# A change to a kernel

A Trainium2 kernel in raw Bass. Each change is traced through the code before it is run; then its result is given, and at the end why.

## The inputs

From the reference program:

~~~python
kernel_name = 'mk_gnn_resnorm_d2_gnn_r8_a79f28'
~~~

The reference program's inputs, by name, type and shape:

~~~text
x: float32 [12500, 64]
src: int32 [200000]
dst: int32 [200000]
edge_attr_16: float32 [200000, 16]
edge_attr_32: float32 [200000, 32]
L0_gnn_W_node: float32 [64, 64]
L0_gnn_W_edge: float32 [16, 4]
L0_gnn_attn_src: float32 [4, 16]
L0_gnn_attn_dst: float32 [4, 16]
L0_gnn_ln_gamma: float32 [64]
L0_gnn_ln_beta: float32 [64]
L1_gnn_W1: float32 [160, 128]
L1_gnn_b1: float32 [128]
L1_gnn_W2: float32 [128, 64]
L1_gnn_b2: float32 [64]
L1_gnn_Wn: float32 [64, 64]
L1_gnn_bn: float32 [64]
~~~

## The kernel

This version passes the check below. Parts that the changes do not touch are left out, as marked.

~~~python
from contextlib import ExitStack
import concourse.bass as bass
from concourse import mybir
F32 = mybir.dt.float32
BF16 = mybir.dt.bfloat16
I32 = mybir.dt.int32
ALU = mybir.AluOpType
ACT = mybir.ActivationFunctionType
AX = mybir.AxisListType
P = 128
N, E = 12500, 200000
D, H, HD = 64, 4, 16
F16, F32E = 16, 32
HID = 128
RECV = HID + D
SLOPE, EPS_SOFTMAX, EPS_LN = 0.2, 1e-8, 1e-5
LANE = 1568
NE = P * LANE
NB = 100
NP = P * NB
NC = 10
QUADS = [(0, 4), (4, 8), (8, NC)]
NPC = NC // 2
NK = NB // NC
REAL_Q = N // NB
ROW = D + 2 * H
ZCOL, MCOL = D, D + H
C0 = 32
K0 = LANE // C0
RING0 = 4
G0E = P // F16
C1 = 8
K1 = LANE // C1
RING1 = 4
G1E = P // F32E
WEIGHT_DMAS_0, WEIGHT_DMAS_1 = 4 + 2 * H + P // F16, P // F32E + 12
ZERO_COLS = 2048
NOWHERE = 1 << 20
def build(nc, x, xT2, src, dst, e16g, e32g, W_node, W_nodeT, W_edge, attn_src, attn_dst, gamma, beta,
          W1, b1, W2, b2, Wn, bn, out):
    table0 = nc.dram_tensor("table0", (NP, ROW), F32).ap()
    dst_term = nc.dram_tensor("dst_term", (NE, H), F32).ap()
    rows0 = nc.dram_tensor("rows0", (NE, ROW), F32).ap()
    table1s = nc.dram_tensor("table1s", (NP, HID), F32).ap()
    table1d = nc.dram_tensor("table1d", (NP, HID), F32).ap()
    recv_term = nc.dram_tensor("recv_term", (NE, HID), F32).ap()
    rows1 = nc.dram_tensor("rows1", (NE, HID), F32).ap()
    table0_q = table0.rearrange("(q b) c -> q b c", b=NB)
# ... lines 49 to 57 left out
    with ExitStack() as ctx:
        ctx.enter_context(nc.allow_non_contiguous_dma(reason="one column of the small tables: a few elements"))
        def sb(name, shape, dt=F32):
            return ctx.enter_context(nc.sbuf_tensor(name, shape, dt))
        def sem(name):
            return ctx.enter_context(nc.semaphore(name))
        ps = ctx.enter_context(nc.psum_tensor("ps", [P, 8, 512], F32))
        src_idx = sb("src_idx", [P, LANE], I32)
        same = sb("same", [P, LANE])
        node_wide = sb("node_wide", [P, NB * D])
        iota_q = sb("iota_q", [P, NC, P])
        below = sb("below", [P, NC, P])
        carry_sel = sb("carry_sel", [P, NC, P])
        zeros = sb("zeros", [P, ZERO_COLS])
# ... lines 72 to 76 left out
        w0 = sb("w0", [P, 2 * ROW])
        acat = sb("acat", [D, 2 * H])
        wnT2 = sb("wnT2", [D, 2 * D])
        we_bd = sb("we_bd", [P, G0E * H])
        w1e_bd = sb("w1e_bd", [P, G1E * HID])
        w1n = sb("w1n", [P, 2, 2 * HID + D])
        bias_row = sb("bias_row", [1, RECV])
        w2 = sb("w2", [HID, D])
        row_bc = sb("row_bc", [P, 3, D])
        a_dst = sb("a_dst", [P, NB, H])
        node_id = sb("node_id", [P, NB])
        node_half = sb("node_half", [P, NB])
        lane_of = sb("lane_of", [P, NB])
        upto = sb("upto", [P, NB + 1])
# ... lines 91 to 93 left out
        tmp_nb = sb("tmp_nb", [P, NB])
# ... lines 95 to 101 left out
        lows = sb("lows", [P, NK + 2])
        eps = sb("eps", [P, 1])
        scrap = sb("scrap", [P, 64])
# ... lines 105 to 107 left out
        ix = [sb(f"ix{s}", [P, C0], I32) for s in range(4)]
# ... lines 109 to 112 left out
        def part(arena, at, *shape):
            size = 1
            for s in shape:
                size *= s
            flat = arena[:, at:at + size]
            if len(shape) == 1:
                return flat
            if len(shape) == 2:
                return flat.rearrange("p (a b) -> p a b", b=shape[1])
            return flat.rearrange("p (a b c) -> p a b c", b=shape[1], c=shape[2])
        G0 = [part(edge_arena, s * C0 * ROW, C0, ROW) for s in range(RING0)]
# ... lines 124 to 131 left out
        node_arena = sb("node_arena", [P, 13120])
        dst_i = part(node_arena, 0, LANE).bitcast(I32)
        LW = LANE + 2
# ... lines 135 to 139 left out
        at = 3 * LANE + LW
        onehot = [part(node_arena, at + r * NC * P // 2, NC * P // 2).bitcast(BF16).rearrange(
            "p (b q) -> p b q", q=P) for r in range(2)]
        at += NC * P
        tab0 = [part(node_arena, at + r * 6 * ROW, 6, ROW) for r in range(2)]
        RG0 = [part(node_arena, r * NC * ROW, NC, ROW) for r in range(2)]
        xc = [part(node_arena, 1440 + r * NC * D, NC, D) for r in range(2)]
        hc = [part(node_arena, 2720 + r * NC * ROW, NC, ROW) for r in range(2)]
# ... lines 148 to 152 left out
        x1T = [part(node_arena, 11200 + j * P, P) for j in range(2)]
# ... lines 154 to 168 left out
        fin = [part(node_arena, 2560 + r * NC * D, NC, D) for r in range(2)]
        PAIRS = NB // 2
        weights_in, weights1_in = sem("weights_in"), sem("weights1_in")
        xT_in, dst_in, nexts_in, src_in, wraps_in = sem("xT_in"), sem("dst_in"), sem("nexts_in"), sem("src_in"), sem("wraps_in")
        cleared, consts = sem("cleared"), sem("consts")
        fused_mm, fused_in = sem("fused_mm"), sem("fused_in")
        tab_mm, tab_out, tab_stored = sem("tab_mm"), sem("tab_out"), sem("tab_stored")
        tab_st = [sem("tab_st0"), sem("tab_st1")]
        ends_ready, dvc = sem("ends_ready"), sem("dvc")
        onehot_ready = sem("onehot_ready")
        row_ready = [sem("row_ready0"), sem("row_ready1")]
        row_free = [sem("row_free0"), sem("row_free1")]
        upto_ready, nodes_ready = sem("upto_ready"), sem("nodes_ready")
# ... lines 182 to 184 left out
        terms_scattered, terms_in, lane_terms_in, terms_ready = sem("terms_scattered"), sem("terms_in"), sem("lane_terms_in"), sem("terms_ready")
        ix0_ready = sem("ix0_ready")
        gathered0 = [sem(f"gathered0_{s}") for s in range(RING0)]
# ... lines 188 to 192 left out
        rows0_stored = [sem("rows0_stored0"), sem("rows0_stored1")]
# ... lines 194 to 201 left out
        x1_ready, x1T_mm, x1T_ready, send_mm, recv_mm = sem("x1_ready"), sem("x1T_mm"), sem("x1T_ready"), sem("send_mm"), sem("recv_mm")
        pss_out, pds_out = sem("pss_out"), sem("pds_out")
        start_ix_ready = sem("start_ix_ready")
        pss_stored, pds_stored, pds_scattered = [sem("pss_st0"), sem("pss_st1")], [sem("pds_st0"), sem("pds_st1")], [sem("pds_sc0"), sem("pds_sc1")]
# ... lines 206 to 213 left out
        rows1_stored = [sem(f"rows1_stored{s}") for s in range(RING1)]
# ... lines 215 to 218 left out
        fin_stored = [sem("fin_stored0"), sem("fin_stored1")]
        block = ctx.enter_context(nc.Block())
        TABG = [min(3, PAIRS - 3 * g) for g in range((PAIRS + 2) // 3)]
        COLS = [(c, min(512, LANE + 1 - c)) for c in range(0, LANE + 1, 512)]
        @block.sync
        def _(sp):
            sp.wait_ge(cleared, 1)
            small = [(wnT2[:, 0:D], W_nodeT), (wnT2[:, D:2 * D], W_nodeT),
                     (w0[0:D, 0:D], W_node), (w0[D:2 * D, ROW:ROW + D], W_node)]
            small += [(acat[HD * h:HD * h + HD, h:h + 1], attn_src[h, :].rearrange("(d a) -> d a", a=1)) for h in range(H)]
            small += [(acat[HD * h:HD * h + HD, H + h:H + h + 1], attn_dst[h, :].rearrange("(d a) -> d a", a=1)) for h in range(H)]
            small += [(we_bd[F16 * j:F16 * j + F16, H * j:H * j + H], W_edge) for j in range(G0E)]
            for a, b in small:
                sp.dma_start(a, b).then_inc(weights_in, 16)
            assert len(small) == WEIGHT_DMAS_0
            for i, s in enumerate([*rows0_stored, *pss_stored, *pds_stored, *fin_stored, *rows1_stored]):
                sp.dma_start(scrap[:, 4 * i:4 * i + 4], zeros[:, 0:4]).then_inc(s, 16)
            sp.dma_start(node_wide[:, :], xT2).then_inc(xT_in, 16)
            sp.dma_start(dst_i, dst).then_inc(dst_in, 16)
            sp.dma_start(ends_i[0:P - 1, 1:2], dst[1:P, 0:1]).then_inc(nexts_in, 16)
            sp.dma_start(ends_i[1:P, 2:3], dst[0:P - 1, LANE - 1:LANE]).then_inc(nexts_in, 16)
            sp.dma_start(src_idx[:, :], src).then_inc(src_in, 16)
            for k in range(3):
                w = min(ZERO_COLS, LANE * H - k * ZERO_COLS)
                sp.dma_start(dst_term_p[:, k * ZERO_COLS:k * ZERO_COLS + w], zeros[:, 0:w]).then_inc(terms_zeroed, 16)
            sp.dma_start(dst_term_p[:, 3 * ZERO_COLS:LANE * H], zeros[:, 0:LANE * H - 3 * ZERO_COLS]).then_inc(terms_zeroed, 16)
            for g, m in enumerate(TABG):
                sp.wait_ge(tab_out, g + 1)
                sp.dma_start(table0_q[:, 6 * g:6 * g + 2 * m, :], tab0[g % 2][:, 0:2 * m, :]).then_inc(tab_st[g % 2], 16)
            later = [(w1e_bd[F32E * j:F32E * j + F32E, HID * j:HID * j + HID], W1[2 * D:2 * D + F32E, :]) for j in range(G1E)]
            for j in range(2):
                later += [(w1n[D * j:D * j + D, j, 0:HID], W1[0:D, :]), (w1n[D * j:D * j + D, j, HID:2 * HID], W1[D:2 * D, :]),
                          (w1n[D * j:D * j + D, j, 2 * HID:2 * HID + D], Wn)]
            later += [(w2[:, :], W2), (bias_row[:, 0:HID], b1.unsqueeze(0)), (bias_row[:, HID:RECV], bn.unsqueeze(0))]
            later += [(row_bc[:, i, :], v.partition_broadcast(P)) for i, v in enumerate((gamma, beta, b2))]
            for a, b in later:
                sp.dma_start(a, b).then_inc(weights1_in, 16)
            assert len(later) == WEIGHT_DMAS_1
            for c in range(2):
                sp.dma_start(edge_terms[c][:, :, :], e16g[:, 4 * c:4 * c + 4, :]).then_inc(e16_in[c], 16)
            sp.wait_ge(upto_ready, 1)
            sp.dma_start(upto[1:P, 0:1], upto[0:P - 1, NB:NB + 1]).then_inc(wraps_in, 16)
            sp.wait_ge(terms_scattered, 16 * NB)
            sp.dma_start(node_wide[:, 0:LANE * H], dst_term_p).then_inc(terms_in, 16)
            def chunk0(c, slot, it):
                par = slot % 2
                for z in range(2):
                    sp.dma_start(recv_flat[:, bass.ds(c * (2 * ZERO_COLS) + z * ZERO_COLS, ZERO_COLS)],
                                 zeros[:, :]).then_inc(recv_zeroed, 16)
                sp.wait_ge(edge_mm, c + 1)
                if not (isinstance(c, int) and c + 2 >= K0):
                    sp.dma_start(edge_terms[par][:, :, :], e16g[:, bass.ds(c * 4 + 8, 4), :]).then_inc(e16_in[par], 16)
                sp.wait_ge(rows0_ready, c + 2)
                sp.dma_start(rows0_p[:, bass.ds(c * C0, C0), :], R0[par]).then_inc(rows0_stored[par], 16)
# ... lines 273 to 282 left out
            def tables(k, r):
                sp.wait_ge(pss_out, k * NPC + (NPC + 2))
                sp.dma_start(table1s_q[:, bass.ds(k * NC, NC), :], PSs[r]).then_inc(pss_stored[r], 16)
                sp.wait_ge(pds_out, k * NPC + (NPC + 2))
                sp.dma_start(table1d_q[:, bass.ds(k * NC, NC), :], PDs[r]).then_inc(pds_stored[r], 16)
            def node_rows(k, r):
                sp.wait_ge(node0_used, k + 1)
                sp.dma_start(xc[r], x_q[:, bass.ds(k * NC + 2 * NC, NC), :]).then_inc(xh_in[r], 16)
                sp.dma_start(hc[r], table0_q[:, bass.ds(k * NC + 2 * NC, NC), :]).then_inc(xh_in[r], 16)
# ... lines 292 to 307 left out
            def chunk1(c, s, loads):
                if loads:
                    sp.wait_ge(edge1_mm, c + 1)
                    sp.dma_start(edge_terms[s][:, 0:2, :], e32g[:, bass.ds(c * 2 + 2 * RING1, 2), :]).then_inc(e32_in[s], 16)
                    sp.wait_ge(recv_used, c + 2)
                    sp.dma_start(X1[s], recv_p[:, bass.ds(c * C1 + RING1 * C1, C1), :]).then_inc(recv_in[s], 16)
                sp.wait_ge(rows1_ready, c + 2)
                sp.dma_start(rows1_p[:, bass.ds(c * C1, C1), :], H1[s]).then_inc(rows1_stored[s], 16)
# ... lines 316 to 320 left out
            def store_out(k, r):
                sp.wait_ge(fin_ready, k + 1)
                sp.dma_start(out_q[:, bass.ds(k * NC, NC), :], fin[r][0:REAL_Q]).then_inc(fin_stored[r], 16)
            with sp.Fori(0, NK // 2) as it:
                for r in range(2):
                    store_out(it * 2 + r, r)
            for r in range(2):
                sp.wait_ge(fin_stored[r], 16 * (NK // 2 + 1))
            sp.wait_ge(terms_zeroed, 64)
            sp.wait_ge(recv_zeroed, 32 * K0)
            for r in range(2):
                sp.wait_ge(pss_stored[r], 16 * (NK // 2 + 1))
                sp.wait_ge(pds_stored[r], 16 * (NK // 2 + 1))
        @block.gpsimd
        def _(pool):
            for a in (w0, we_bd, acat, w1e_bd, w1n):
                pool.memset(a[:], 0.0)
            pool.memset(zeros[:, :], 0.0)
            pool.memset(upto[0:1, 0:1], 0.0)
            pool.memset(ends_i[:, 1:2], 2 * NP)
            pool.memset(ends_i[:, 2:3], -1).then_inc(cleared, 1)
            pool.memset(ones[:, :], 1.0)
            pool.memset(ident[:, :], 0.0)
            pool.memset(eps[:, :], EPS_LN).then_inc(cleared, 1)
            pool.wait_ge(cleared, 2)
            pool.affine_select(out=ident[:, :], in_=ident[:, :], compare_op=ALU.not_equal, fill=1.0, base=0,
                               pattern=[[-1, P]], channel_multiplier=1)
# ... lines 348 to 356 left out
            for r in range(2):
                pool.dma_start(scrap[:, 56 + 4 * r:60 + 4 * r], zeros[:, 0:4]).then_inc(pds_scattered[r], 16)
            gather_turn = pool.alloc_register("gather_turn")
            free_turn = pool.alloc_register("free_turn")
            out_turn = pool.alloc_register("out_turn")
            def gather0(slot):
                for u in range(C0):
                    pool.indirect_dma_start(G0[slot][:, u, :], None, table0,
                                            bass.IndirectOffsetOnAxis(ap=ix[slot][:, u:u + 1], axis=0)).then_inc(gathered0[slot], 16)
            for r in range(2):
                pool.wait_ge(tab_st[r], 16 * (len(TABG) // 2 + (len(TABG) % 2) * (1 - r)))
            for slot in range(RING0):
                pool.wait_ge(ix0_ready, slot + 1)
                gather0(slot)
            pool.wait_ge(nodes_ready, 1)
            pool.indirect_dma_start(lane_rows[:, :], None, table0,
                                    bass.IndirectOffsetOnAxis(ap=ends_i[:, 0:1], axis=0)).then_inc(lane_terms_in, 16)
            pool.wait_ge(terms_zeroed, 64)
            for b in range(NB):
                pool.indirect_dma_start(dst_term, bass.IndirectOffsetOnAxis(ap=start_idx[:, b:b + 1], axis=0),
                                        a_dst[:, b, :], None, bounds_check=NE - 1, oob_is_err=False).then_inc(terms_scattered, 16)
            pool.reg_mov(gather_turn, RING0 + 1)
            pool.reg_mov(free_turn, 2)
            with pool.Fori(0, (K0 - 1) // RING0 - 1) as it:
                for slot in range(RING0):
                    pool.wait_ge(nodes_ready, 1)
                    pool.wait_ge(ix0_ready, gather_turn)
                    pool.wait_ge(rows0_ready, free_turn)
                    pool.reg_add(gather_turn, gather_turn, 1)
                    pool.reg_add(free_turn, free_turn, 1)
                    gather0(slot)
            pool.wait_ge(ix0_ready, K0)
            pool.wait_ge(rows0_ready, K0 - 3)
            gather0(0)
            def gather_last(r, rows, RG, done):
                for b in range(NC):
                    pool.indirect_dma_start(RG[r][:, b, :], None, rows,
                                            bass.IndirectOffsetOnAxis(ap=end_ix[r][:, b:b + 1], axis=0)).then_inc(done[r], 16)
            def scatter_first(r):
                for b in range(NC):
                    pool.indirect_dma_start(recv_term, bass.IndirectOffsetOnAxis(ap=start_ix[r][:, b:b + 1], axis=0),
                                            PDs[r][:, b, :], None, bounds_check=NE - 1, oob_is_err=False).then_inc(pds_scattered[r], 16)
# ... lines 399 to 427 left out
            def gather1(slot):
                for u in range(C1):
                    pool.indirect_dma_start(G1[slot][:, u, :], None, table1s,
                                            bass.IndirectOffsetOnAxis(ap=ix[slot][:, u:u + 1], axis=0)).then_inc(gathered1[slot], 16)
# ... lines 432 to 455 left out
            with pool.Fori(0, NK // 2 - 1) as it:
                for r in range(2):
                    pool.wait_ge(nodes_ready, 1)
                    pool.wait_ge(end1_ix_ready, gather_turn)
                    pool.reg_add(gather_turn, gather_turn, 1)
                    gather_last(r, rows1, RG1, rg1_in)
        @block.tensor
        def _(pe):
            def mm(out_, lhsT, rhs, start=True, stop=True):
                return pe.matmul(out_, lhsT, rhs, start=start, stop=stop)
            pe.wait_ge(weights_in, 16 * WEIGHT_DMAS_0)
            mm(ps[:, 7, 0:2 * H], wnT2[:, :], acat[:, :]).then_inc(fused_mm, 1)
            pe.wait_ge(xT_in, 16)
            pe.wait_ge(fused_in, 1)
            for g, m in enumerate(TABG):
                if g >= 4:
                    pe.wait_ge(tab_out, g - 3)
                for j in range(m):
                    pair = 3 * g + j
                    last = mm(ps[:, g % 4, j * 2 * ROW:(j + 1) * 2 * ROW], node_wide[:, pair * P:pair * P + P], w0[:, :])
                last.then_inc(tab_mm, 1)
            pe.wait_ge(seg_mm, 1)
            mm(ps[:, 7, 128:256], ones[:, :], below[:, 0, :]).then_inc(fused_mm, 1)
            pe.wait_ge(seg_mm, 2)
            pe.transpose(ps[:, 7, 256:384], same_seg[:, :], ident[:, :]).then_inc(fused_mm, 1)
            pe.wait_ge(seg_mm, 3)
            pe.wait_ge(tab_out, len(TABG))
            with pe.Fori(0, NK // 2) as it:
                for r in range(2):
                    pe.wait_ge(onehot_ready, it * 2 + (r + 1))
                    for b in range(NC):
                        pe.wait_ge(row_free[b % 2], it * NC + (r * NC // 2 + b // 2 + 1))
                        for c, w in COLS:
                            o = ps[:, 4 * (b % 2) + c // 512, 0:w]
# ... lines 490 to 494 left out
            def scores(c, par, it2):
                pe.wait_ge(e16_in[par], it2 * 16 + 16)
                pe.wait_ge(edge_mm_free, c + 1)
                for g in range(4):
                    last = mm(ps[:, par, 32 * g:32 * g + 32], edge_terms[par][:, g, :], we_bd[:, :])
                last.then_inc(edge_mm, 1)
# ... lines 501 to 519 left out
            def carry(k):
                pe.wait_ge(sel_ready, k + 1)
                pe.wait_ge(cc_ready, k + 1)
                for b in range(NC):
                    last = mm(ps[:, b // 5, (b % 5) * ROW:(b % 5 + 1) * ROW], carry_sel[:, b, :], carry0[:, :])
                last.then_inc(carried, 1)
            def project(k, r, next_carry):
                def turned(g):
                    pe.transpose(ps[:, 2 + (r + g) % 2, 0:P], x1c[r][:, 2 * g:2 * g + 2, :].rearrange("p a b -> p (a b)"),
                                 ident[:, :]).then_inc(x1T_mm, 1)
                pe.wait_ge(x1_ready, k + 1)
                turned(0)
                for g in range(NPC):
                    turn = (r + g) % 2
                    if g + 1 < NPC:
                        turned(g + 1)
                    pe.wait_ge(x1T_ready, k * NPC + (g + 1))
                    pe.wait_ge(pss_out, k * NPC + (g + 1))
                    for j in range(2):
                        last = mm(ps[:, 4 + turn, j * HID:(j + 1) * HID], x1T[turn], w1n[:, j, 0:HID])
                    last.then_inc(send_mm, 1)
                    pe.wait_ge(pds_out, k * NPC + (g + 1))
                    for j in range(2):
                        o = ps[:, 6 + turn, j * RECV:(j + 1) * RECV]
                        mm(o, x1T[turn], w1n[:, j, HID:HID + RECV], True, False)
                        last = mm(o, ones[0:1, :], bias_row[:, :], False, True)
                    last.then_inc(recv_mm, 1)
                    if g == 2 and next_carry:
                        carry(k + 2)
# ... lines 549 to 559 left out
            def edge1(c, s, it):
                pe.wait_ge(e32_in[s], it * 16 + 16)
                pe.wait_ge(pre_ready, c + 1)
                for g in range(2):
                    last = mm(ps[:, 2 * s + g, :], edge_terms[s][:, g, :], w1e_bd[:, :])
                last.then_inc(edge1_mm, 1)
# ... lines 566 to 594 left out
        def _(act):
            def ix_copy(slot, cols, width, ready):
                act.activation(ix[slot][:, 0:width], src_idx[:, cols], ACT.Copy).then_inc(ready, 1)
# ... lines 598 to 610 left out
            def turn0(c, slot, copies):
                act.wait_ge(expo_ready, c + 1)
                act.activation(wq[:, :, :], expo[:, :, :], ACT.Exp).then_inc(wq_ready, 1)
                if copies:
                    ix_copy(slot, bass.ds(c * C0 + RING0 * C0, C0), C0, ix0_ready)
# ... lines 616 to 623 left out
            act.activation(big_c, big_b, ACT.Exp).then_inc(carry_exp, 1)
            def root(turn, variance, std):
                act.wait_ge(variance, turn + 1)
                act.activation(rstd, var, ACT.Sqrt, bias=eps[:, 0:1], scale=1.0 / D).then_inc(std, 1)
            def carries_out(k):
                act.wait_ge(carried, k + 1)
                act.wait_ge(cc_free, k + 1)
                act.activation(cc.rearrange("p (a b) c -> p a (b c)", a=2), ps[:, 0:2, 0:5 * ROW], ACT.Copy).then_inc(cc_ready, 1)
            def project(k, r, pairs):
                for g in pairs:
                    turn = (r + g) % 2
                    pair = slice(2 * g, 2 * g + 2)
                    act.wait_ge(x1T_mm, k * NPC + (g + 1 + NPC))
                    act.activation(x1T[turn], ps[:, 2 + turn, 0:P], ACT.Copy).then_inc(x1T_ready, 1)
                    act.wait_ge(send_mm, k * NPC + (g + 1))
                    act.activation(PSs[r][:, pair, :].rearrange("p b f -> p (b f)"), ps[:, 4 + turn, 0:2 * HID],
                                   ACT.Copy).then_inc(pss_out, 1)
                    bank = ps[:, 6 + turn, 0:2 * RECV].rearrange("p (b f) -> p b f", f=RECV)
                    act.wait_ge(recv_mm, k * NPC + (g + 1))
                    act.activation(PDs[r][:, pair, :], bank[:, :, 0:HID], ACT.Copy)
                    act.activation(node_wide[:, bass.ds(k * (NC * D) + 2 * g * D, 2 * D)].rearrange("p (b f) -> p b f", f=D),
                                   bank[:, :, HID:RECV], ACT.Copy).then_inc(pds_out, 1)
            def slots(k, r, it):
                act.wait_ge(pss_stored[r], it * 16 + 16)
                act.wait_ge(pds_stored[r], it * 16 + 16)
                act.wait_ge(pds_scattered[r], it * (16 * NC) + 16)
                act.reg_add(spare, spare, 1)
                act.activation(start_ix[r][:, :], start_idx[:, bass.ds(k * NC, NC)], ACT.Copy).then_inc(start_ix_ready, 1)
            def turn(k, r, it, last=False):
                act.wait_ge(e8_ready, k + 1)
                act.activation(f8, e8, ACT.Exp).then_inc(f8_ready, 1)
                if r is not None:
                    slots(k - 1, r, it)
                    project(k - 1, r, (0, 1, 2))
                root(k * 2, var_ready, std_ready)
                if not last:
                    carries_out(k + 1)
                if r is not None:
                    project(k - 1, r, (3, 4))
                root(k * 2 + 1, var_ready, std_ready)
# ... lines 664 to 673 left out
            def turn1(c, s, it, copies):
                act.wait_ge(rows1_stored[s], it * 16 + 16)
                act.wait_ge(pre_ready, c + (1 + RING1))
                act.activation(H1[s], G1[s], ACT.Relu).then_inc(relu_done, 1)
                if copies:
                    ix_copy(s, bass.ds(c * C1 + RING1 * C1, C1), C1, ix1_ready)
# ... lines 680 to 684 left out
            def turned(k, r):
                for n, (lo, hi) in enumerate(QUADS):
                    act.wait_ge(rgT_mm, k * len(QUADS) + (n + 1))
                    act.activation(rgT[n][:, 0:(hi - lo) * P], ps[:, 4 + n, 0:(hi - lo) * P], ACT.Copy).then_inc(rgT_ready, 1)
                act.activation(end_ix[r][:, :], end_idx[:, bass.ds(k * NC + 2 * NC, NC)], ACT.Copy).then_inc(end1_ix_ready, 1)
# ... lines 690 to 699 left out
        def _(dve):
            done = [0]
            def link(ins):
                done[0] += 1
                ins.then_inc(dv, 1)
                dve.wait_ge(dv, done[0])
# ... lines 706 to 714 left out
            dve.memset(end_idx[:, NB:NB + 2 * NC], 0)
            dve.memset(R0[1][:, C0 - 1, :], 0.0).then_inc(rows0_ready, 1)
            dve.wait_ge(fused_mm, 1)
            dve.tensor_copy(w0[0:D, D:ROW], ps[0:D, 7, 0:2 * H])
            dve.tensor_copy(w0[D:2 * D, ROW + D:2 * ROW], ps[D:2 * D, 7, 0:2 * H]).then_inc(fused_in, 1)
            for g, m in enumerate(TABG):
                dve.wait_ge(tab_mm, g + 1)
                if g >= 2:
                    dve.wait_ge(tab_st[g % 2], 16 * (g // 2))
                bank = ps[:, g % 4, 0:2 * m * ROW].rearrange("p (b c) -> p b c", c=ROW)
                dve.tensor_copy(a_dst[:, 6 * g:6 * g + 2 * m, :], bank[:, :, MCOL:ROW])
                dve.tensor_copy(tab0[g % 2][:, 0:2 * m, :], bank).then_inc(tab_out, 1)
            dve.wait_ge(dst_in, 16)
            dve.wait_ge(nexts_in, 32)
            dve.wait_ge(consts, 1)
            dve.tensor_copy(ends_i[:, 0:1], dst_i[:, 0:1])
# ... lines 731 to 743 left out
            def lanes_hot(k, r):
                link(ts(below[:, :, :], iota_q[:, :, :], lows[:, k], None, ALU.is_ge))
                stt(onehot[r], iota_q[:, :, :], nexts[:, k], below[:, :, :], ALU.is_lt, ALU.mult).then_inc(onehot_ready, 1)
            lanes_hot(slice(0, 1), 0)
            link(dve.tensor_copy(node_half[:, 0:1], node_half[:, 0:1]))
# ... lines 749 to 751 left out
            ends_done = dve.tensor_copy(tmp_nb[:, 0:1], node_half[:, 0:1])
            ends_done.then_inc(ends_ready, 1)
            ts(below[:, 0, :], ident[:, :], ends[:, 3:4], None, ALU.mult).then_inc(seg_mm, 1)
            dve.wait_ge(fused_mm, 2)
            stt(same_seg[:, :], ps[:, 7, 128:256], ends[:, 0:1], earlier[:, :], ALU.is_equal, ALU.mult).then_inc(seg_mm, 1)
            dve.wait_ge(fused_mm, 3)
            dve.tensor_copy(same_segT[:, :], ps[:, 7, 256:384]).then_inc(seg_mm, 1)
            row = ps[:, 0:4, :].rearrange("p a b -> p (a b)")
            per = 2
            base = done[0]
            with dve.Fori(0, NK // 2) as it:
                for r in range(2):
                    for b in range(0, NC, 2):
                        col = it * (2 * NC) + (r * NC + b)
                        dve.wait_ge(row_ready[0], it * NC + (r * NC // 2 + b // 2 + 1))
                        ts(junk_v, row[:, 0:LANE], node_id[:, bass.ds(col, 1)], 0.0, ALU.is_le, ALU.add,
                           accum_out=upto[:, bass.ds(col + 1, 1)])
                        ts(lane_of[:, bass.ds(col, 1)], row[:, LANE:LANE + 1], 1.0, None, ALU.mult).then_inc(row_free[0], 1)
                    dve.wait_ge(row_ready[1], it * NC + (r * NC // 2 + NC // 2))
                    ts(below[:, :, :], iota_q[:, :, :], lows[:, bass.ds(it * 2 + (r + 2), 1)], None, ALU.is_ge).then_inc(dvc, 1)
                    dve.wait_ge(dvc, it * 2 + (r + 1))
                    stt(onehot[r], iota_q[:, :, :], nexts[:, bass.ds(it * 2 + (r + 2), 1)], below[:, :, :],
                        ALU.is_lt, ALU.mult).then_inc(onehot_ready, 1)
            dve.wait_ge(row_free[0], NB // 2 + 1)
            dve.wait_ge(row_free[1], NB // 2 + 1)
            odd = upto[:, 2:NB + 1:2]
            link(ts(odd, odd, 0.5, LANE / 2, ALU.mult, ALU.add))
            link(stt(upto[:, 1:NB + 1], lane_of[:, :], float(LANE), upto[:, 1:NB + 1], ALU.mult, ALU.add))
            link(ts(tmp_nb[:, :], upto[:, 1:NB + 1], 1.0, 0.0, ALU.subtract, ALU.max))
            dve.tensor_copy(end_idx[:, 0:NB], tmp_nb[:, :]).then_inc(upto_ready, 1)
            dve.wait_ge(upto_ready, 1)
            dve.wait_ge(wraps_in, 16)
            link(tt(degree[:, :], upto[:, 1:NB + 1], upto[:, 0:NB], ALU.subtract))
            link(ts(has[:, :], degree[:, :], 1.0, None, ALU.min))
            link(ts(degree[:, :], degree[:, :], 1.0, None, ALU.max))
            link(dve.reciprocal(inv_deg[:, :], degree[:, :]))
            link(tt(inv_deg[:, :], inv_deg[:, :], has[:, :], ALU.mult))
            link(ts(tmp_nb[:, :], has[:, :], -float(NOWHERE), float(NOWHERE), ALU.mult, ALU.add))
            link(tt(tmp_nb[:, :], tmp_nb[:, :], upto[:, 0:NB], ALU.add))
            link(dve.tensor_copy(start_idx[:, :], tmp_nb[:, :]))
            dve.tensor_copy(end_ix[0][:, :], end_idx[:, 0:NC])
            link(dve.tensor_copy(end_ix[1][:, :], end_idx[:, NC:2 * NC]))
            dve.sem_inc(nodes_ready, 1)
# ... lines 795 to 800 left out
            dve.wait_ge(rows0_ready, 1)
            def wide(ap, shape):
                return ap.to_broadcast(shape)
            def turn0(c, slot, it):
# ... lines 805 to 807 left out
                M = R[:, :, MCOL:ROW]
# ... lines 809 to 857 left out
            def choose(k, ready):
                ts(carry_sel[:, :, :], iota_q[:, :, :], firsts[:, bass.ds(k, 1)], None, ALU.is_equal).then_inc(ready, 1)
            def norm(chain, turn, variance, std):
                chain(dve.tensor_reduce(mu, ya, AX.X, ALU.add))
                chain(ts(mu, mu, 1.0 / D, None, ALU.mult))
                chain(tt(ya, ya, wide(mu.unsqueeze(2), [P, NC, D]), ALU.subtract))
                chain(tt(sq, ya, ya, ALU.mult))
                dve.tensor_reduce(var, sq, AX.X, ALU.add).then_inc(variance, 1)
                dve.wait_ge(std, turn + 1)
                chain(dve.reciprocal(rstd, rstd))
            def chained(sem_, start, steps):
                n = [0]
                def chain(ins):
                    n[0] += 1
                    ins.then_inc(sem_, 1)
                    dve.wait_ge(sem_, start + n[0])
                def end():
                    assert n[0] == steps, n[0]
                return chain, end
# ... lines 877 to 1015 left out
def kernel(**inputs):
# ... lines 1017 to 1021 left out
    lanes = lambda v, fill: np.concatenate([v, np.full((NE - E,) + v.shape[1:], fill, v.dtype)])
    def grouped(v, per):
        f = v.shape[1]
        v = lanes(v, 0).reshape(P, LANE // per, per, f)
        return np.ascontiguousarray(v.transpose(2, 3, 1, 0).reshape(per * f, LANE // per, P))
    arrays = {
        "x_d": xp,
        "xT2_d": np.ascontiguousarray(xp.reshape(P, NB // 2, 2, D).transpose(2, 3, 1, 0).reshape(2 * D, NB // 2 * P)),
        "src_d": lanes(a["src"], 0).reshape(P, LANE),
        "dst_d": lanes(a["dst"], N).reshape(P, LANE),
        "e16g_d": grouped(a["edge_attr_16"], G0E),
        "e32g_d": grouped(a["edge_attr_32"], G1E),
        "W_node_d": a["L0_gnn_W_node"],
        "W_nodeT_d": np.ascontiguousarray(a["L0_gnn_W_node"].T),
    }
    for name in ("L0_gnn_W_edge", "L0_gnn_attn_src", "L0_gnn_attn_dst", "L0_gnn_ln_gamma", "L0_gnn_ln_beta",
                 "L1_gnn_W1", "L1_gnn_b1", "L1_gnn_W2", "L1_gnn_b2", "L1_gnn_Wn", "L1_gnn_bn"):
        arrays[name + "_d"] = a[name]
    nc = bacc.Bacc("TRN2", target_bir_lowering=False, num_devices=1)
    args = [nc.dram_tensor(n, v.shape, mybir.dt.from_np(v.dtype), kind="ExternalInput").ap() for n, v in arrays.items()]
    args.append(nc.dram_tensor("out_d", (N, D), F32, kind="ExternalOutput").ap())
# ... lines 1043 to 1045 left out
~~~

## The check

Each version is built for the chip and then run in the instruction-level simulator with its race detector on. The run must end, and the outputs must be finite and agree with the reference within bounds. A version can fail by a data race, a semaphore race, a deadlock, NaN or inf, wrong values, a read of memory that it has not written, or a refusal by the build. The simulator fills memory that was never written with NaN and refuses most reads of bytes that still belong to an earlier tile.

## Change 1, to the kernel above

~~~diff
--- before.py
+++ after.py
@@ -33,11 +33,13 @@
 K1 = LANE // C1
 RING1 = 4
 G1E = P // F32E
-WEIGHT_DMAS_0, WEIGHT_DMAS_1 = 4 + 2 * H + P // F16, P // F32E + 12
+WEIGHT_DMAS_0, WEIGHT_DMAS_1 = 3, 9
+XPARTS = 5
+TABS = 4
 ZERO_COLS = 2048
 NOWHERE = 1 << 20
-def build(nc, x, xT2, src, dst, e16g, e32g, W_node, W_nodeT, W_edge, attn_src, attn_dst, gamma, beta,
-          W1, b1, W2, b2, Wn, bn, out):
+def build(nc, x, xT2, src, dst, e16g, e32g, W_node2, W_nodeT2, attn2, W_edge_bd, W1e_bd, W1n, gamma, beta,
+          b1, W2, b2, bn, out):
     table0 = nc.dram_tensor("table0", (NP, ROW), F32).ap()
     dst_term = nc.dram_tensor("dst_term", (NE, H), F32).ap()
     rows0 = nc.dram_tensor("rows0", (NE, ROW), F32).ap()
@@ -141,7 +143,7 @@
         onehot = [part(node_arena, at + r * NC * P // 2, NC * P // 2).bitcast(BF16).rearrange(
             "p (b q) -> p b q", q=P) for r in range(2)]
         at += NC * P
-        tab0 = [part(node_arena, at + r * 6 * ROW, 6, ROW) for r in range(2)]
+        tab0 = [part(node_arena, at + r * 6 * ROW, 6, ROW) for r in range(TABS)]
         RG0 = [part(node_arena, r * NC * ROW, NC, ROW) for r in range(2)]
         xc = [part(node_arena, 1440 + r * NC * D, NC, D) for r in range(2)]
         hc = [part(node_arena, 2720 + r * NC * ROW, NC, ROW) for r in range(2)]
@@ -169,11 +171,13 @@
         fin = [part(node_arena, 2560 + r * NC * D, NC, D) for r in range(2)]
         PAIRS = NB // 2
         weights_in, weights1_in = sem("weights_in"), sem("weights1_in")
-        xT_in, dst_in, nexts_in, src_in, wraps_in = sem("xT_in"), sem("dst_in"), sem("nexts_in"), sem("src_in"), sem("wraps_in")
+        xT_in = [sem(f"xT_in{i}") for i in range(XPARTS)]
+        dst_in, nexts_in, src_in, wraps_in = sem("dst_in"), sem("nexts_in"), sem("src_in"), sem("wraps_in")
         cleared, consts = sem("cleared"), sem("consts")
         fused_mm, fused_in = sem("fused_mm"), sem("fused_in")
         tab_mm, tab_out, tab_stored = sem("tab_mm"), sem("tab_out"), sem("tab_stored")
-        tab_st = [sem("tab_st0"), sem("tab_st1")]
+        tab_st = [sem(f"tab_st{i}") for i in range(TABS)]
+        starts_ready = sem("starts_ready")
         ends_ready, dvc = sem("ends_ready"), sem("dvc")
         onehot_ready = sem("onehot_ready")
         row_ready = [sem("row_ready0"), sem("row_ready1")]
@@ -222,34 +226,28 @@
         COLS = [(c, min(512, LANE + 1 - c)) for c in range(0, LANE + 1, 512)]
         @block.sync
         def _(sp):
+            for a, b in ((wnT2[:, :], W_nodeT2), (acat[:, :], attn2), (w0[:, :], W_node2)):
+                sp.dma_start(a, b).then_inc(weights_in, 16)
+            for i in range(XPARTS):
+                w = NB // 2 * P // XPARTS
+                sp.dma_start(node_wide[:, i * w:i * w + w], xT2[:, i * w:i * w + w]).then_inc(xT_in[i], 16)
+            sp.dma_start(dst_i, dst).then_inc(dst_in, 16)
             sp.wait_ge(cleared, 1)
-            small = [(wnT2[:, 0:D], W_nodeT), (wnT2[:, D:2 * D], W_nodeT),
-                     (w0[0:D, 0:D], W_node), (w0[D:2 * D, ROW:ROW + D], W_node)]
-            small += [(acat[HD * h:HD * h + HD, h:h + 1], attn_src[h, :].rearrange("(d a) -> d a", a=1)) for h in range(H)]
-            small += [(acat[HD * h:HD * h + HD, H + h:H + h + 1], attn_dst[h, :].rearrange("(d a) -> d a", a=1)) for h in range(H)]
-            small += [(we_bd[F16 * j:F16 * j + F16, H * j:H * j + H], W_edge) for j in range(G0E)]
-            for a, b in small:
-                sp.dma_start(a, b).then_inc(weights_in, 16)
-            assert len(small) == WEIGHT_DMAS_0
-            for i, s in enumerate([*rows0_stored, *pss_stored, *pds_stored, *fin_stored, *rows1_stored]):
-                sp.dma_start(scrap[:, 4 * i:4 * i + 4], zeros[:, 0:4]).then_inc(s, 16)
-            sp.dma_start(node_wide[:, :], xT2).then_inc(xT_in, 16)
-            sp.dma_start(dst_i, dst).then_inc(dst_in, 16)
             sp.dma_start(ends_i[0:P - 1, 1:2], dst[1:P, 0:1]).then_inc(nexts_in, 16)
             sp.dma_start(ends_i[1:P, 2:3], dst[0:P - 1, LANE - 1:LANE]).then_inc(nexts_in, 16)
             sp.dma_start(src_idx[:, :], src).then_inc(src_in, 16)
+            for g, m in enumerate(TABG):
+                sp.wait_ge(tab_out, g + 1)
+                sp.dma_start(table0_q[:, 6 * g:6 * g + 2 * m, :], tab0[g % TABS][:, 0:2 * m, :]).then_inc(tab_st[g % TABS], 16)
+            sp.wait_ge(cleared, 2)
+            for i, s in enumerate([*rows0_stored, *pss_stored, *pds_stored, *fin_stored, *rows1_stored]):
+                sp.dma_start(scrap[:, 4 * i:4 * i + 4], zeros[:, 0:4]).then_inc(s, 16)
             for k in range(3):
                 w = min(ZERO_COLS, LANE * H - k * ZERO_COLS)
                 sp.dma_start(dst_term_p[:, k * ZERO_COLS:k * ZERO_COLS + w], zeros[:, 0:w]).then_inc(terms_zeroed, 16)
             sp.dma_start(dst_term_p[:, 3 * ZERO_COLS:LANE * H], zeros[:, 0:LANE * H - 3 * ZERO_COLS]).then_inc(terms_zeroed, 16)
-            for g, m in enumerate(TABG):
-                sp.wait_ge(tab_out, g + 1)
-                sp.dma_start(table0_q[:, 6 * g:6 * g + 2 * m, :], tab0[g % 2][:, 0:2 * m, :]).then_inc(tab_st[g % 2], 16)
-            later = [(w1e_bd[F32E * j:F32E * j + F32E, HID * j:HID * j + HID], W1[2 * D:2 * D + F32E, :]) for j in range(G1E)]
-            for j in range(2):
-                later += [(w1n[D * j:D * j + D, j, 0:HID], W1[0:D, :]), (w1n[D * j:D * j + D, j, HID:2 * HID], W1[D:2 * D, :]),
-                          (w1n[D * j:D * j + D, j, 2 * HID:2 * HID + D], Wn)]
-            later += [(w2[:, :], W2), (bias_row[:, 0:HID], b1.unsqueeze(0)), (bias_row[:, HID:RECV], bn.unsqueeze(0))]
+            later = [(we_bd[:, :], W_edge_bd), (w1e_bd[:, :], W1e_bd), (w1n[:, :, :], W1n), (w2[:, :], W2),
+                     (bias_row[:, 0:HID], b1.unsqueeze(0)), (bias_row[:, HID:RECV], bn.unsqueeze(0))]
             later += [(row_bc[:, i, :], v.partition_broadcast(P)) for i, v in enumerate((gamma, beta, b2))]
             for a, b in later:
                 sp.dma_start(a, b).then_inc(weights1_in, 16)
@@ -333,12 +331,10 @@
                 sp.wait_ge(pds_stored[r], 16 * (NK // 2 + 1))
         @block.gpsimd
         def _(pool):
-            for a in (w0, we_bd, acat, w1e_bd, w1n):
-                pool.memset(a[:], 0.0)
-            pool.memset(zeros[:, :], 0.0)
-            pool.memset(upto[0:1, 0:1], 0.0)
             pool.memset(ends_i[:, 1:2], 2 * NP)
             pool.memset(ends_i[:, 2:3], -1).then_inc(cleared, 1)
+            pool.memset(zeros[:, :], 0.0)
+            pool.memset(upto[:, 0:1], 0.0)
             pool.memset(ones[:, :], 1.0)
             pool.memset(ident[:, :], 0.0)
             pool.memset(eps[:, :], EPS_LN).then_inc(cleared, 1)
@@ -363,18 +359,31 @@
                 for u in range(C0):
                     pool.indirect_dma_start(G0[slot][:, u, :], None, table0,
                                             bass.IndirectOffsetOnAxis(ap=ix[slot][:, u:u + 1], axis=0)).then_inc(gathered0[slot], 16)
-            for r in range(2):
-                pool.wait_ge(tab_st[r], 16 * (len(TABG) // 2 + (len(TABG) % 2) * (1 - r)))
-            for slot in range(RING0):
-                pool.wait_ge(ix0_ready, slot + 1)
-                gather0(slot)
-            pool.wait_ge(nodes_ready, 1)
+            for r in range(TABS):
+                pool.wait_ge(tab_st[r], 16 * len(range(r, len(TABG), TABS)))
+            pool.wait_ge(ends_ready, 1)
             pool.indirect_dma_start(lane_rows[:, :], None, table0,
                                     bass.IndirectOffsetOnAxis(ap=ends_i[:, 0:1], axis=0)).then_inc(lane_terms_in, 16)
+            def gather_columns(lo, hi):
+                for t in range(lo, hi):
+                    slot, u = divmod(t, C0)
+                    if u == 0:
+                        pool.wait_ge(ix0_ready, slot + 1)
+                    pool.indirect_dma_start(G0[slot][:, u, :], None, table0,
+                                            bass.IndirectOffsetOnAxis(ap=ix[slot][:, u:u + 1], axis=0)).then_inc(gathered0[slot], 16)
+            def scatter_terms(lo, hi):
+                for b in range(lo, hi):
+                    pool.indirect_dma_start(dst_term, bass.IndirectOffsetOnAxis(ap=start_idx[:, b:b + 1], axis=0),
+                                            a_dst[:, b, :], None, bounds_check=NE - 1, oob_is_err=False).then_inc(terms_scattered, 16)
+            gather_columns(0, C0)
             pool.wait_ge(terms_zeroed, 64)
-            for b in range(NB):
-                pool.indirect_dma_start(dst_term, bass.IndirectOffsetOnAxis(ap=start_idx[:, b:b + 1], axis=0),
-                                        a_dst[:, b, :], None, bounds_check=NE - 1, oob_is_err=False).then_inc(terms_scattered, 16)
+            for k in range(NK):
+                pool.wait_ge(starts_ready, k + 1)
+                scatter_terms(max(1, k * NC), k * NC + NC)
+                gather_columns(C0 + 3 * k, C0 + 3 * k + 3)
+            pool.wait_ge(nodes_ready, 1)
+            scatter_terms(0, 1)
+            gather_columns(C0 + 3 * NK, RING0 * C0)
             pool.reg_mov(gather_turn, RING0 + 1)
             pool.reg_mov(free_turn, 2)
             with pool.Fori(0, (K0 - 1) // RING0 - 1) as it:
@@ -465,13 +474,14 @@
                 return pe.matmul(out_, lhsT, rhs, start=start, stop=stop)
             pe.wait_ge(weights_in, 16 * WEIGHT_DMAS_0)
             mm(ps[:, 7, 0:2 * H], wnT2[:, :], acat[:, :]).then_inc(fused_mm, 1)
-            pe.wait_ge(xT_in, 16)
             pe.wait_ge(fused_in, 1)
             for g, m in enumerate(TABG):
                 if g >= 4:
                     pe.wait_ge(tab_out, g - 3)
                 for j in range(m):
                     pair = 3 * g + j
+                    if pair % (PAIRS // XPARTS) == 0:
+                        pe.wait_ge(xT_in[pair // (PAIRS // XPARTS)], 16)
                     last = mm(ps[:, g % 4, j * 2 * ROW:(j + 1) * 2 * ROW], node_wide[:, pair * P:pair * P + P], w0[:, :])
                 last.then_inc(tab_mm, 1)
             pe.wait_ge(seg_mm, 1)
@@ -630,11 +640,17 @@
                 act.wait_ge(cc_free, k + 1)
                 act.activation(cc.rearrange("p (a b) c -> p a (b c)", a=2), ps[:, 0:2, 0:5 * ROW], ACT.Copy).then_inc(cc_ready, 1)
             def project(k, r, pairs):
+                def transposed(g):
+                    turn = (r + g) % 2
+                    act.wait_ge(x1T_mm, k * NPC + (g + 1 + NPC))
+                    act.activation(x1T[turn], ps[:, 2 + turn, 0:P], ACT.Copy).then_inc(x1T_ready, 1)
                 for g in pairs:
                     turn = (r + g) % 2
                     pair = slice(2 * g, 2 * g + 2)
-                    act.wait_ge(x1T_mm, k * NPC + (g + 1 + NPC))
-                    act.activation(x1T[turn], ps[:, 2 + turn, 0:P], ACT.Copy).then_inc(x1T_ready, 1)
+                    if g == 0:
+                        transposed(0)
+                    if g + 1 < NPC:
+                        transposed(g + 1)
                     act.wait_ge(send_mm, k * NPC + (g + 1))
                     act.activation(PSs[r][:, pair, :].rearrange("p b f -> p (b f)"), ps[:, 4 + turn, 0:2 * HID],
                                    ACT.Copy).then_inc(pss_out, 1)
@@ -719,11 +735,11 @@
             dve.tensor_copy(w0[D:2 * D, ROW + D:2 * ROW], ps[D:2 * D, 7, 0:2 * H]).then_inc(fused_in, 1)
             for g, m in enumerate(TABG):
                 dve.wait_ge(tab_mm, g + 1)
-                if g >= 2:
-                    dve.wait_ge(tab_st[g % 2], 16 * (g // 2))
+                if g >= TABS:
+                    dve.wait_ge(tab_st[g % TABS], 16 * (g // TABS))
                 bank = ps[:, g % 4, 0:2 * m * ROW].rearrange("p (b c) -> p b c", c=ROW)
                 dve.tensor_copy(a_dst[:, 6 * g:6 * g + 2 * m, :], bank[:, :, MCOL:ROW])
-                dve.tensor_copy(tab0[g % 2][:, 0:2 * m, :], bank).then_inc(tab_out, 1)
+                dve.tensor_copy(tab0[g % TABS][:, 0:2 * m, :], bank).then_inc(tab_out, 1)
             dve.wait_ge(dst_in, 16)
             dve.wait_ge(nexts_in, 32)
             dve.wait_ge(consts, 1)
@@ -757,8 +773,7 @@
             dve.wait_ge(fused_mm, 3)
             dve.tensor_copy(same_segT[:, :], ps[:, 7, 256:384]).then_inc(seg_mm, 1)
             row = ps[:, 0:4, :].rearrange("p a b -> p (a b)")
-            per = 2
-            base = done[0]
+            STEPSC = 6
             with dve.Fori(0, NK // 2) as it:
                 for r in range(2):
                     for b in range(0, NC, 2):
@@ -767,19 +782,31 @@
                         ts(junk_v, row[:, 0:LANE], node_id[:, bass.ds(col, 1)], 0.0, ALU.is_le, ALU.add,
                            accum_out=upto[:, bass.ds(col + 1, 1)])
                         ts(lane_of[:, bass.ds(col, 1)], row[:, LANE:LANE + 1], 1.0, None, ALU.mult).then_inc(row_free[0], 1)
-                    dve.wait_ge(row_ready[1], it * NC + (r * NC // 2 + NC // 2))
-                    ts(below[:, :, :], iota_q[:, :, :], lows[:, bass.ds(it * 2 + (r + 2), 1)], None, ALU.is_ge).then_inc(dvc, 1)
-                    dve.wait_ge(dvc, it * 2 + (r + 1))
+                    dve.wait_ge(row_free[0], it * NC + (r * NC // 2 + NC // 2 + 1))
+                    dve.wait_ge(row_free[1], it * NC + (r * NC // 2 + NC // 2 + 1))
+                    counts = upto[:, bass.ds(it * (2 * NC) + (r * NC + 1), NC)]
+                    before = upto[:, bass.ds(it * (2 * NC) + r * NC, NC)]
+                    odd = counts.rearrange("p (a two) -> p a two", two=2)[:, :, 1]
+                    n = [0]
+                    def step(ins):
+                        n[0] += 1
+                        ins.then_inc(dvc, 1)
+                        dve.wait_ge(dvc, it * (2 * STEPSC) + (r * STEPSC + n[0]))
+                    step(ts(odd, odd, 0.5, LANE / 2, ALU.mult, ALU.add))
+                    step(stt(counts, lane_of[:, bass.ds(it * (2 * NC) + r * NC, NC)], float(LANE), counts, ALU.mult, ALU.add))
+                    t10 = tmp_nb[:, 0:NC]
+                    step(tt(t10, counts, before, ALU.subtract))
+                    step(ts(t10, t10, 1.0, None, ALU.min))
+                    step(ts(t10, t10, -float(NOWHERE), float(NOWHERE), ALU.mult, ALU.add))
+                    tt(start_idx[:, bass.ds(it * (2 * NC) + r * NC, NC)], t10, before, ALU.add).then_inc(starts_ready, 1)
+                    step(ts(below[:, :, :], iota_q[:, :, :], lows[:, bass.ds(it * 2 + (r + 2), 1)], None, ALU.is_ge))
                     stt(onehot[r], iota_q[:, :, :], nexts[:, bass.ds(it * 2 + (r + 2), 1)], below[:, :, :],
                         ALU.is_lt, ALU.mult).then_inc(onehot_ready, 1)
-            dve.wait_ge(row_free[0], NB // 2 + 1)
-            dve.wait_ge(row_free[1], NB // 2 + 1)
-            odd = upto[:, 2:NB + 1:2]
-            link(ts(odd, odd, 0.5, LANE / 2, ALU.mult, ALU.add))
-            link(stt(upto[:, 1:NB + 1], lane_of[:, :], float(LANE), upto[:, 1:NB + 1], ALU.mult, ALU.add))
+                    assert n[0] == STEPSC
             link(ts(tmp_nb[:, :], upto[:, 1:NB + 1], 1.0, 0.0, ALU.subtract, ALU.max))
             dve.tensor_copy(end_idx[:, 0:NB], tmp_nb[:, :]).then_inc(upto_ready, 1)
             dve.wait_ge(upto_ready, 1)
+            dve.wait_ge(starts_ready, NK)
             dve.wait_ge(wraps_in, 16)
             link(tt(degree[:, :], upto[:, 1:NB + 1], upto[:, 0:NB], ALU.subtract))
             link(ts(has[:, :], degree[:, :], 1.0, None, ALU.min))
@@ -788,7 +815,7 @@
             link(tt(inv_deg[:, :], inv_deg[:, :], has[:, :], ALU.mult))
             link(ts(tmp_nb[:, :], has[:, :], -float(NOWHERE), float(NOWHERE), ALU.mult, ALU.add))
             link(tt(tmp_nb[:, :], tmp_nb[:, :], upto[:, 0:NB], ALU.add))
-            link(dve.tensor_copy(start_idx[:, :], tmp_nb[:, :]))
+            link(dve.tensor_copy(start_idx[:, 0:1], tmp_nb[:, 0:1]))
             dve.tensor_copy(end_ix[0][:, :], end_idx[:, 0:NC])
             link(dve.tensor_copy(end_ix[1][:, :], end_idx[:, NC:2 * NC]))
             dve.sem_inc(nodes_ready, 1)
@@ -1024,6 +1051,12 @@
         f = v.shape[1]
         v = lanes(v, 0).reshape(P, LANE // per, per, f)
         return np.ascontiguousarray(v.transpose(2, 3, 1, 0).reshape(per * f, LANE // per, P))
+    def placed(shape, blocks):
+        m = np.zeros(shape, blocks[0][2].dtype)
+        for row, col, v in blocks:
+            m[row:row + v.shape[0], col:col + v.shape[1]] = v
+        return m
+    W1 = a["L1_gnn_W1"]
     arrays = {
         "x_d": xp,
         "xT2_d": np.ascontiguousarray(xp.reshape(P, NB // 2, 2, D).transpose(2, 3, 1, 0).reshape(2 * D, NB // 2 * P)),
@@ -1031,11 +1064,16 @@
         "dst_d": lanes(a["dst"], N).reshape(P, LANE),
         "e16g_d": grouped(a["edge_attr_16"], G0E),
         "e32g_d": grouped(a["edge_attr_32"], G1E),
-        "W_node_d": a["L0_gnn_W_node"],
-        "W_nodeT_d": np.ascontiguousarray(a["L0_gnn_W_node"].T),
+        "W_node2_d": placed((2 * D, 2 * ROW), [(j * D, j * ROW, a["L0_gnn_W_node"]) for j in range(2)]),
+        "W_nodeT2_d": np.ascontiguousarray(np.tile(a["L0_gnn_W_node"].T, (1, 2))),
+        "attn2_d": placed((D, 2 * H), [(h * HD, i * H + h, a[n][h][:, None]) for i, n in
+                                       enumerate(("L0_gnn_attn_src", "L0_gnn_attn_dst")) for h in range(H)]),
+        "W_edge_bd_d": placed((P, G0E * H), [(j * F16, j * H, a["L0_gnn_W_edge"]) for j in range(G0E)]),
+        "W1e_bd_d": placed((P, G1E * HID), [(j * F32E, j * HID, W1[2 * D:]) for j in range(G1E)]),
+        "W1n_d": placed((P, 2 * (HID + RECV)), [(j * D, j * (HID + RECV), np.concatenate(
+            [W1[0:D], W1[D:2 * D], a["L1_gnn_Wn"]], axis=1)) for j in range(2)]).reshape(P, 2, HID + RECV),
     }
-    for name in ("L0_gnn_W_edge", "L0_gnn_attn_src", "L0_gnn_attn_dst", "L0_gnn_ln_gamma", "L0_gnn_ln_beta",
-                 "L1_gnn_W1", "L1_gnn_b1", "L1_gnn_W2", "L1_gnn_b2", "L1_gnn_Wn", "L1_gnn_bn"):
+    for name in ("L0_gnn_ln_gamma", "L0_gnn_ln_beta", "L1_gnn_b1", "L1_gnn_W2", "L1_gnn_b2", "L1_gnn_bn"):
         arrays[name + "_d"] = a[name]
     nc = bacc.Bacc("TRN2", target_bir_lowering=False, num_devices=1)
     args = [nc.dram_tensor(n, v.shape, mybir.dt.from_np(v.dtype), kind="ExternalInput").ap() for n, v in arrays.items()]
~~~

### Trace

1. Hunks, in order.
- Constants: `WEIGHT_DMAS_0, WEIGHT_DMAS_1 = 3, 9`, `XPARTS = 5`, `TABS = 4`; new `build` arguments.
- `tab0`: four slots in `node_arena`. `xT_in`: list of 5; `tab_st`: list of 4; new `starts_ready`.
- SP: whole-tensor weight loads, x in five parts, table stores ahead of the zero fills; `we_bd` moves to `weights1_in`.
- Pool: memsets removed, `upto[:, 0:1]` cleared on all partitions, `lane_rows` gathered after `ends_ready`, scatters interleaved with gathers.
- PE: x waits per part. ACT: `project` copies one transpose ahead.
- DVE: `TABS` slots, start indices per chunk in the row loop, final `start_idx` write cut to column 0.
- Host: padded weight arrays.

2. Host shapes. D=64, ROW=72, HID=128, RECV=192. `W_node2_d` is (128,144), as is `w0`; `W_nodeT2_d` is (64,128), as is `wnT2`; `attn2_d` is (64,8). `W_edge_bd_d` is (128,32) and `W1e_bd_d` (128,512). `W1n_d` is (128,2,320), and `w1n`'s last dimension is 2*128+64=320. Each block lies where the old small DMA put it, and `np.zeros` replaces the removed memsets. The order of `arrays`, then gamma, beta, b1, W2, b2, bn, out, equals the new signature.

3. Weight counts. Three DMAs give `weights_in` 48, and PE waits 16*3. `later` has 6+3=9 entries, equal to `WEIGHT_DMAS_1`. DVE writes `w0[0:D, D:ROW]` after `fused_mm` 1, which PE issues only after 48, so the load of `w0` has landed. This closes.

4. Is `we_bd` loaded before `scores` reads it? It formerly counted in `weights_in`; it now counts in `weights1_in`. `scores` itself waits `e16_in` and `edge_mm_free`. SP issues `later` before e16, and the Trainium skill's DMA page states that DMAs from one engine are not ordered. The wait on `weights1_in` lies in lines left out. Its position is undecided here and stays a residual doubt, with no printed line showing a fault.

5. x parts. w = 6400/5 = 1280 columns, ten pairs. Pair 0 waits part 0, pair 10 part 1, pair 40 part 4; pair 49 reads columns 6272 to 6400, inside part 4. Each part has its own semaphore and one increment of 16.

6. Table ring. Slots start at 4704+1570+1280=7554, 432 floats each, ending at 9282, below 13120. There are 17 groups. Group 4 waits `tab_st[0]` 16, group 16 waits `tab_st[0]` 64, after stores 0, 4, 8 and 12. Pool waits 80, 64, 64, 64 by `len(range(r, len(TABG), TABS))`. Could a later arena tenant meet slots 2 and 3? Later node-phase views follow gathers, and Pool passes `for r in range(TABS):` before any gather. PSUM reuse is still held by `pe.wait_ge(tab_out, g - 3)`.

7. Clears. `cleared` 1 now stands on the second `ends_i` memset, and SP waits 1 before the two `ends_i` DMAs. `zeros` is filled afterwards; SP waits 2, attached to the eps memset, before its first read of `zeros`. The loads that precede both waits have destinations that Pool no longer clears. DVE reads `upto` column 0 only after `dve.wait_ge(consts, 1)`; the producer of `consts` is left out, in Pool's lines after its own wait for `cleared` 2 or nearby.

8. Row loop on DVE. At k=0 it waits `row_free` 6 on both semaphores; at k=1, 11; at k=9 (it=4, r=1), 40+5+5+1=51, the old final value 50+1. Those waits cover both parities of `upto` and `lane_of`. The removed `row_ready[1]` wait protected `onehot[r]` from overwrite. Is that lost? `row_free[1]` follows the reader of the odd rows, and the reader follows PE's row; `row_free[0]` covers even row 8. PE has therefore finished with chunk k before `onehot[r]` is written for k+2.

9. `dvc`. Steps are odd, counts, difference, min, NOWHERE, below: six, as asserted. First trip waits 1..6, r=1 waits 7..12, it=4 r=1 ends at 4*12+6+6=60. The printed lines have no other use of `dvc`.

10. Values. counts at k are columns 10k+1..10k+10; local index 1 is column 10k+2, matching old `upto[:, 2:NB+1:2]`. `before` starts at 10k, already converted by the preceding chunk's waited second step. ACT meanwhile fills columns of chunk k+1, disjoint. The sum is at most 2^20+200704, exact in fp32 and legal into int32. Column 0 for partitions above 0 uses 0 instead of the wrapped value; is it used? `scatter_terms(max(1, k * NC), ...)` skips it, and `start_idx[:, 0:1]` is rewritten after `wraps_in`, then read after `nodes_ready`.

11. `t10` reuse. The last `tt` of a chunk reads `t10` without a step wait, but the next `step` on `below` waits for a later instruction of the same FIFO queue, so the next write of `tmp_nb` comes after. The same order puts the read of `upto` column 0 before `upto_ready` lets SP overwrite it.

12. Pool. Scatters: 9+9*10+1=100, as SP's `16 * NB` expects; all follow `terms_zeroed` 64. Gathers: 0..31, then three per chunk to 61, then 62..127. `ix0_ready` is tested at t=0, 32, 64, 96. Each slot gets 32 increments, as `gather0` gave. `lane_rows` needs `ends_i[:, 0:1]`, copied on DVE before `ends_done`, which carries `ends_ready`; lines 731 to 743 are left out. Nothing in the printed row loop waits for Pool, so no cycle appears.

13. SP order. Zero fills now wait for all 17 `tab_out`, which need only tab stores and PE. `terms_zeroed` therefore arrives without Pool's scatters.

14. ACT `project`. `transposed(g + 1)` overwrites `x1T` used by g-1; `recv_mm` for g-1 was waited in the preceding trip. At g=0 the two buffers were last used by the preceding chunk's pairs 3 and 4, both waited. PSUM: PE's `turned(2)` follows its wait for `x1T_ready` 1, so bank 2+turn is read before reuse.

15. Could the lookahead hang? In pass (0,1,2), ACT at g=2 needs `turned(3)`. PE issues that at the start of g=2, before `carry(k + 2)`, and needs only x1T_ready 2 and outputs already given. `transposed(4)` comes after `carries_out`, in the pass (3,4). PE's `turned(4)` follows its carry. No cycle.

16. Weighing. The riskiest access whose order is printed is the early scatter through `start_idx`, closed by `pool.wait_ge(starts_ready, k + 1)` and the skipped column 0. The lookahead is closed by the `recv_mm` wait. The unseen place of the `weights1_in` wait is the remaining risk. The forecast is a pass.

Verdict before the run: it passes the check (chance of passing: 72 in 100).

### Result

The version passed the check.

## Why change 1 passed

A near version failed with a data race:

~~~text
RaceCondition: Single-core race (core 0)
READ(zeros) without proper synchronization with prior op WRITE(zeros) which is Pool instruction #7, but this READ is only synchronized with Pool instructions through #6. The current op is SDMA packets on HWDGE queue of SP (qSPDynamicHW) engines 0,1,2,3,4,5,6,7,8,9,10,11,12,13,14,15 (#29 on engine 0).
Prior Instruction I-571 :  PL Memset out=[dt.float32@zeros_set:[[2048, 128], [1, 2048]]] mode=Const constant=0 
[cut]
~~~

From that version to this one:

~~~diff
--- before.py
+++ after.py
@@ -240,4 +240,5 @@
                 sp.wait_ge(tab_out, g + 1)
                 sp.dma_start(table0_q[:, 6 * g:6 * g + 2 * m, :], tab0[g % TABS][:, 0:2 * m, :]).then_inc(tab_st[g % TABS], 16)
+            sp.wait_ge(cleared, 2)
             for i, s in enumerate([*rows0_stored, *pss_stored, *pds_stored, *fin_stored, *rows1_stored]):
                 sp.dma_start(scrap[:, 4 * i:4 * i + 4], zeros[:, 0:4]).then_inc(s, 16)
~~~

The most breakable place is the `zeros` tile. In the passing kernel `pool.memset(zeros[:, :], 0.0)` stood ahead of the memset carrying the first `cleared` increment, so `sp.wait_ge(cleared, 1)` covered every SP read of it. Change 1 moves that memset behind the first increment, so a wait for 1 now covers only the `ends_i` clears. The added `sp.wait_ge(cleared, 2)`, met by the eps memset that follows it on Pool, stands before SP's first reads of `zeros`.

The near version lacks exactly that line. The 17 `tab_out` waits before the reads count DVE copies, which printed lines tie to PE and SP loads, not to the `zeros` memset. The message agrees: the WRITE is the `zeros` memset, Pool #7, and the READ is synchronized only through #6, likely the second `ends_i` memset. The reader is an SP DMA; likely the first `scrap` copy, since 3+5+1+2+1+17 = 29 SP DMAs precede it.

The deciding rule, from code and message: a wait covers only work up to the increment that meets it. The Trainium skill has each Q7 core start the next instruction after finishing its share of the last. `zeros` and `eps` both start at partition 0, so a complete eps memset implies a complete `zeros` memset. No run on a chip is shown.

The trace in hindsight. The forecast was right. Step 7 decided it: it placed the `zeros` fill after the first `cleared` increment and found SP's wait for 2 before its first read, which is what the near version lacks. Step 16 ranked the `start_idx` scatter and the `weights1_in` wait as the risks and did not name `zeros`. Step 4 rested on left-out lines for `weights1_in`; the pass settles in the simulator only that `we_bd` is ordered before `scores`. Step 7's producer of `consts` "or nearby" was a guess, and steps 8 and 12 leaned partly on left-out ACT and DVE lines.

To carry over. When a change moves a memset behind the increment that used to cover it, check that every reader on another queue waits for a later increment; here waits on other engines' progress did not order SP's reads of `zeros`.
